# A change to a kernel

A Trainium2 kernel in raw Bass. Each change is traced through the code before it is run; then its result is given, and at the end why.

## The reference

~~~python
import numpy as np
import jax
import jax.numpy as jnp
def _softmax(x, axis=-1):
    return jax.nn.softmax(x, axis=axis)
def _gelu(x):
    return jax.nn.gelu(x, approximate=True)
def _silu(x):
    return jax.nn.silu(x)
def _sigmoid(x):
    return jax.nn.sigmoid(x)
def _layernorm(x, axis=-1, eps=1e-05):
    m = jnp.mean(x, axis=axis, keepdims=True)
    v = jnp.var(x, axis=axis, keepdims=True)
    return (x - m) / jnp.sqrt(v + eps)
def _scatter_add(tgt, idx, src, axis=0):
    return tgt.at[idx].add(src)
def _segment_sum(src, seg, n):
    return jax.ops.segment_sum(src, seg, n)
kernel_name = 'mk_gnn_ffn_d1_gnn_r32_8a2679'
def setup_inputs(seed: int=0):
    np.random.seed(seed)
    _w = jnp.asarray
    def _rec_inputs():
        import jax
        import jax.numpy as jnp
        _gk = jax.random.key(seed)
        x = -0.0002117 + 1 * jax.random.normal(jax.random.fold_in(_gk, 1), (3125, 256), jnp.float32)
        _s = jax.random.randint(jax.random.fold_in(_gk, 2), (25000,), 0, 3125, jnp.int32)
        _d = jax.random.randint(jax.random.fold_in(_gk, 3), (25000,), 0, 3125, jnp.int32)
        _loop = jnp.arange(3125, dtype=jnp.int32)
        src = jnp.concatenate([_s, _d, _loop])
        dst = jnp.concatenate([_d, _s, _loop])
        _o = jnp.argsort(dst, stable=True)
        src = src[_o]
        dst = dst[_o]
        return (x, src, dst)
    x, src, dst = _rec_inputs()
    def _L0_gnn_setup():
        import jax, jax.numpy as jnp
        import numpy as np
        key = jax.random.key(seed)
        k1, k2, k3 = jax.random.split(key, 3)
        N, E, D_IN, D_OUT = (3125, 100000, 256, 256)
        x = jax.random.normal(k1, (N, D_IN), dtype=jnp.float32)
        W = jax.random.normal(k2, (D_OUT, D_IN), dtype=jnp.float32) * (1.0 / np.sqrt(D_IN))
        edge_index = jax.random.randint(k3, (2, E), 0, N, dtype=jnp.int32)
        return {'x': x, 'W': W, 'edge_index': edge_index}
    _L0_gnn_all = _L0_gnn_setup()
    _L0_gnn_in = {k: v for k, v in _L0_gnn_all.items() if k in ('W',)}
    del _L0_gnn_all
    def _L0_ffn_setup():
        import jax, jax.numpy as jnp
        import numpy as np
        NUM_EXPERTS = 8
        TOP_K = 2
        B, S, D = (8, 256, 256)
        def _moe(tokens, router_w, w1, b1, w2, b2):
            N = tokens.shape[0]
            E = router_w.shape[0]
            logits = tokens.astype(jnp.float32) @ router_w.astype(jnp.float32).T
            probs = jax.nn.softmax(logits, axis=-1)
            rw, re = jax.lax.top_k(probs, TOP_K)
            if TOP_K > 1:
                rw = rw / jnp.maximum(rw.sum(-1, keepdims=True), 1e-12)
            rw = rw.astype(tokens.dtype)
            combine = jnp.zeros((N, E), tokens.dtype).at[jnp.arange(N)[:, None], re].set(rw)
            out = tokens
            for e in range(E):
                h = jax.nn.gelu(tokens @ w1[e] + b1[e], approximate=False)
                y = h @ w2[e] + b2[e]
                out = out + combine[:, e:e + 1] * y
            return out
        key = jax.random.key(seed)
        ks = jax.random.split(key, 4)
        scale = 1.0 / np.sqrt(D).astype(np.float32)
        return {'input_embeddings': jax.random.normal(ks[0], (B, S, D), jnp.float32), 'router_w': jax.random.normal(ks[1], (NUM_EXPERTS, D), jnp.float32) * scale, 'w1': jax.random.normal(ks[2], (NUM_EXPERTS, D, D), jnp.float32) * scale, 'b1': jnp.zeros((NUM_EXPERTS, D), jnp.float32), 'w2': jax.random.normal(ks[3], (NUM_EXPERTS, D, D), jnp.float32) * scale, 'b2': jnp.zeros((NUM_EXPERTS, D), jnp.float32)}
    _L0_ffn_all = _L0_ffn_setup()
    _L0_ffn_in = {k: v for k, v in _L0_ffn_all.items() if k in ('router_w', 'w1', 'b1', 'w2', 'b2')}
    del _L0_ffn_all
    return {'x': x, 'src': src, 'dst': dst, 'L0_gnn_W': _L0_gnn_in['W'], 'L0_ffn_router_w': _L0_ffn_in['router_w'], 'L0_ffn_w1': _L0_ffn_in['w1'], 'L0_ffn_b1': _L0_ffn_in['b1'], 'L0_ffn_w2': _L0_ffn_in['w2'], 'L0_ffn_b2': _L0_ffn_in['b2']}
def reference(x, src, dst, L0_gnn_W, L0_ffn_router_w, L0_ffn_w1, L0_ffn_b1, L0_ffn_w2, L0_ffn_b2):
    import jax
    import jax.numpy as jnp
    def _L0_gnn_ref(x, W, edge_index):
        import jax, jax.numpy as jnp
        import numpy as np
        N = x.shape[0]
        loops = jnp.arange(N, dtype=edge_index.dtype)
        src = jnp.concatenate([edge_index[0], loops])
        dst = jnp.concatenate([edge_index[1], loops])
        deg = jax.ops.segment_sum(jnp.ones_like(src, dtype=x.dtype), src, num_segments=N)
        deg_rsqrt = jax.lax.rsqrt(deg)
        vals = deg_rsqrt[src] * deg_rsqrt[dst]
        h = x @ W.T
        msgs = vals[:, None] * h[dst]
        out = jax.ops.segment_sum(msgs, src, num_segments=N)
        return out
    def _L0_ffn_ref(input_embeddings, router_w, w1, b1, w2, b2):
        import jax, jax.numpy as jnp
        import numpy as np
        NUM_EXPERTS = 8
        TOP_K = 2
        B, S, D = (8, 256, 256)
        def _moe(tokens, router_w, w1, b1, w2, b2):
            N = tokens.shape[0]
            E = router_w.shape[0]
            logits = tokens.astype(jnp.float32) @ router_w.astype(jnp.float32).T
            probs = jax.nn.softmax(logits, axis=-1)
            rw, re = jax.lax.top_k(probs, TOP_K)
            if TOP_K > 1:
                rw = rw / jnp.maximum(rw.sum(-1, keepdims=True), 1e-12)
            rw = rw.astype(tokens.dtype)
            combine = jnp.zeros((N, E), tokens.dtype).at[jnp.arange(N)[:, None], re].set(rw)
            out = tokens
            for e in range(E):
                h = jax.nn.gelu(tokens @ w1[e] + b1[e], approximate=False)
                y = h @ w2[e] + b2[e]
                out = out + combine[:, e:e + 1] * y
            return out
        b, s, d = input_embeddings.shape
        tokens = input_embeddings.reshape(b * s, d)
        return _moe(tokens, router_w, w1, b1, w2, b2).reshape(b, s, d)
    edge_index = jnp.stack([src, dst])
    x = x + _L0_gnn_ref(_layernorm(x, axis=-1), L0_gnn_W, edge_index)
    x = x + _L0_ffn_ref(_layernorm(x, axis=-1)[None], L0_ffn_router_w, L0_ffn_w1, L0_ffn_b1, L0_ffn_w2, L0_ffn_b2)[0]
    return x
_drawn_inputs = setup_inputs
def setup_inputs(seed=0):
    import zlib
    import numpy as np
    out = dict(_drawn_inputs(seed))
    spreads = {'L0_ffn_b1': (0.0, 0.33), 'L0_ffn_b2': (0.0, 0.1)}
    factors = {}
    for name, (base, spread) in spreads.items():
        noise = np.random.default_rng([zlib.crc32(name.encode()), seed]).standard_normal(out[name].shape)
        drawn = base * np.exp(spread * noise) if base else spread * noise
        out[name] = jnp.asarray(drawn.astype(out[name].dtype))
    for name, factor in factors.items():
        out[name] = (out[name] * factor).astype(out[name].dtype)
    return out
~~~

## The kernel

This version passes the check below. Parts that the changes do not touch are left out, as marked.

~~~python
import concourse.bass as bass
from concourse import mybir
from contextlib import ExitStack
F32 = mybir.dt.float32
F16 = mybir.dt.float16
BF16 = mybir.dt.bfloat16
I32 = mybir.dt.int32
U32 = mybir.dt.uint32
ALU = mybir.AluOpType
ACT = mybir.ActivationFunctionType
AXX = mybir.AxisListType.X
P = 128
def gnn_moe(nc, x, src, dst, W, router_w, w1, b1, w2, b2, out):
    N, D = x.shape
    E = src.shape[0]
    NE = router_w.shape[0]
    KD = D // P
    NT = -(-N // P)
    NP = NT * P
# ... lines 20 to 22 left out
    GPT = P // GROUP
    NG = NT * GPT
    J = 3
    WIN = J * P
    COLS = GROUP * NT
    BT = 5
    NB = NT // BT
    HG = NG // 2
    EC = 104
    EQ = 4
    NCH = EC * EQ
    EP = NCH * P
    TAB = EP + 4 * P
    PADNODE = NP
    PADVAL = float(PADNODE * NP + PADNODE)
# ... lines 38 to 44 stand in the diff
        def sb(name, shape, dt):
            return ctx.enter_context(nc.sbuf_tensor(name, shape, dt))
        def sem(name):
            return ctx.enter_context(nc.semaphore(name))
        X = sb("X", [P, NT, D], F32)
        identf = sb("identf", [P, P], F32)
        identh = sb("identh", [P, P], F16)
        WT = sb("WT", [P, KD, D], F32)
        rs = sb("rs", [P, NT], F32)
        rs2 = sb("rs2", [P, NT], F32)
# ... lines 55 to 60 stand in the diff
        wpow = sb("wpow", [1, 2], I32)
        deg = sb("deg", [P, NT], F32)
        stats = sb("stats", [P, NT, 6], F32)
# ... lines 64 to 68 left out
        xT = sb("xT", [P, 5, KD, P], F32)
        Wsb = xT[:, 0:KD, :, :].rearrange("p h k n -> p h (k n)")
        rw = xT[0:NE, KD, :, :].rearrange("p k n -> p (k n)")
        b1s = xT[0:NE, KD + 1, :, :].rearrange("p k n -> p (k n)")
        ARENA = 57600
        arena = sb("arena", [P, ARENA], F16)
        lowhot = arena[:, 0:P * NCH].rearrange("p (j c) -> p j c", c=NCH)
        AT = arena[:, 0:2 * NT * BT * P].rearrange("p (s a k c) -> p s a k c", s=2, a=NT, k=BT)
        o = 2 * NT * BT * P
        H = arena[:, o:o + 2 * NT * D].rearrange("p (s t d) -> p s t d", s=2, t=NT)
# ... lines 79 to 92 stand in the diff
        def lay(base, first, end):
            at = [first]
            def piece(rows, shape, dt):
                n = 1
                for d in shape:
                    n *= d
                size = n * (2 if dt == F16 else 4)
                v = base[0:rows, at[0] // 2:(at[0] + size) // 2]
                at[0] += size
                assert at[0] <= end
                v = v if dt == F16 else v.bitcast(dt)
                if len(shape) == 2:
                    v = v.rearrange("p (a b) -> p a b", b=shape[1])
                if len(shape) == 3:
                    v = v.rearrange("p (a b c) -> p a b c", b=shape[1], c=shape[2])
                return v
            return piece
# ... lines 110 to 119 left out
        lowh = early(P, [NCH], F16)
        highh = early(P, [NCH], F16)
        highhot = early(P, [NT, NCH], F16)
        cmpb = early(P, [NCH], F32)
# ... lines 124 to 131 stand in the diff
        lowwI = late(P, [J, NG], I32)
        keywI = late(P, [J, NG], I32)
        lowk = late(P, [J, NG], F32)
        key = late(P, [J, NG], F32)
        tail = lay(arena, 2 * P * NCH, 2 * ARENA)
        rowm = tail(1, [NCH], F32)
        rowp = tail(1, [NCH], F32)
        grow = tail(P, [2, P], F32)
# ... lines 140 to 146 stand in the diff
        comb = moe(P, [NT, NE], F32)
        top = moe(P, [NT, 8], F32)
        topf = moe(P, [NT, 2], F32)
# ... lines 150 to 158 stand in the diff
        chmax = sb("chmax", [EC, EQ], F32)
        thrg = sb("thrg", [P, 2], F32)
        thr = sb("thr", [P, 2], F32)
# ... lines 162 to 168 left out
        kwin = sb("kwin", [1, MAXR], F32)
        roundsI = sb("roundsI", [1, 1], I32)
        gbase = sb("gbase", [P, J, NG], F32)
# ... lines 172 to 178 stand in the diff
        iota8 = sb("iota8", [P, NT, NE], F32)
        lt3 = sb("lt3", [P, NT], F32)
        done = sb("done", [1, 1], F32)
        bank = [ctx.enter_context(nc.psum_tensor(f"bank{i}", [P, 512], F32)) for i in range(8)]
# ... lines 183 to 194 left out
        s_mb = sem("prefix_maxima_spread")
# ... lines 196 to 199 left out
        s_rounds = sem("rounds_ready")
# ... lines 201 to 209 left out
        s_xn = sem("normalised_rows_ready")
        s_tr = sem("row_transposes_in_psum")
        s_xT = sem("row_transposes_copied")
# ... lines 213 to 219 left out
        s_wb = sem("feature_range_scale_spread")
# ... lines 221 to 226 left out
        s_cnt = sem("counts_in_psum")
# ... lines 228 to 233 left out
        s_b1e = sem("pair_biases_ready")
        s_window = sem("window_starts_seen")
        s_lg1 = sem("tile_logits_in_psum")
        s_round_end = sem("round_done")
# ... lines 238 to 244 stand in the diff
        s_exd = sem("exponentials_ready")
        s_comb = sem("combine_ready")
        s_cT = sem("combine_transposes_in_psum")
# ... lines 248 to 254 stand in the diff
        s_yd = sem("expert_outputs_added")
        s_out = sem("outputs_written")
        block = ctx.enter_context(nc.Block())
        HR = 5
        CB = 2
        TB = 2
# ... lines 261 to 264 left out
        assert AB == BT == 5 and GPT == 8
        FREE_Y = 2 * BT
        HALFC = BT * P // 2
# ... lines 268 to 273 stand in the diff
        def row_slot(q):
            return bank[q][:, 0:D]
        def feat_slot(q):
            return bank[q][:, D:2 * D]
# ... lines 278 to 300 left out
        def _(sp):
# ... lines 302 to 304 left out
            for ten, dram in ((edst, dst), (esrc, src)):
# ... lines 306 to 308 left out
                sp.dma_start(ten[whole:whole + 1, 0:rest],
                             dram[whole * EQ * P:E].rearrange("(p c) -> p c", p=1)).then_inc(s_edges, 16)
            sp.dma_start(Wsb, W.rearrange("(h p) c -> p h c", p=P)).then_inc(s_w, 16)
            sp.dma_start(rw, router_w).then_inc(s_w, 16)
            sp.dma_start(b1s, b1).then_inc(s_w, 16)
# ... lines 314 to 317 left out
            sp.dma_start(X[0:cut, FULL, :], x[FULL * P:FULL * P + cut, :]).then_inc(s_x, 16)
            sp.dma_start(X[cut:TAIL, FULL, :], x[FULL * P + cut:N, :]).then_inc(s_x, 16)
            sp.wait_ge(s_val, 1)
            sp.wait_ge(s_const, 1)
# ... lines 322 to 339 stand in the diff
                             X[:, t:t + 6, :]).then_inc(s_out, 16)
            sp.wait_ge(s_yd, AR + NE * NT)
            sp.dma_start(out[FULL * P:FULL * P + cut, :], X[0:cut, FULL, :]).then_inc(s_out, 16)
            sp.dma_start(out[FULL * P + cut:N, :], X[cut:TAIL, FULL, :]).then_inc(s_out, 16)
            sp.wait_ge(s_out, 16 * (FULL // 6 + 2))
        @block.gpsimd
        def _(pool):
# ... lines 347 to 350 left out
            pool.memset(X[:, FULL, :], 0.0).then_inc(s_pad, 1)
            pool.sem_inc(s_hadd, HR)
            pool.sem_inc(s_aa, AR)
            pool.sem_inc(s_x2, HR)
            n = [0]
            def const(ins):
                n[0] += 1
                ins.then_inc(s_const, 1)
# ... lines 359 to 361 left out
            const(pool.memset(padrow[:], PADVAL))
            const(pool.memset(identf[:], 0.0))
            pool.wait_ge(s_const, n[0])
# ... lines 365 to 370 stand in the diff
            iota(kwin[:], [[WIN, MAXR]], 0)
            iota(keytabf[:], [[1, NT], [NT, GROUP]], 0)
            iota(gbase[:], [[0, J], [COLS, NG]], 0)
            iota(iota8[:], [[0, NT], [1, NE]], 0)
# ... lines 375 to 391 left out
            with pool.Fori(0, NT // 5) as i:
                for q in range(5):
                    t = i * 5 + q
                    pool.wait_ge(s_hself, t + 1 + HR)
                    xt = X[:, bass.ds(t, 1), :].rearrange("p o d -> p (o d)")
                    pool.tensor_tensor(xt, xt, hself[:, q, :], ALU.add).then_inc(s_hadd, 1)
            R = pool.value_load(roundsI[0:1, 0:1], min_val=1, max_val=MAXR)
            with pool.Fori(0, R) as r:
                pool.wait_ge(s_idx, r + 2)
                pool.wait_ge(s_wt, r + 1)
                pool.sem_inc(s_window, 1)
                gather_windows()
                with pool.Fori(0, NB) as b:
                    with pool.Fori(0, BT) as k:
                        for q in range(BT):
                            pool.wait_ge(s_ac, r * AGR + b * NT + k * BT + (q + AR + 1))
                            xt = X[:, bass.ds(k * BT + q, 1), :].rearrange("p o d -> p (o d)")
                            pool.tensor_tensor(xt, xt, aggs[:, q, :], ALU.add).then_inc(s_aa, 1)
            pool.wait_ge(s_wg, R * 32 + 32)
            pool.sem_inc(s_window, 1)
            pool.memset(done[:], 0.0).then_inc(s_round_end, 1)
# ... lines 413 to 420 stand in the diff
        def _(act):
            act.sem_inc(s_cc, CB)
            act.sem_inc(s_tc, TB)
# ... lines 424 to 429 stand in the diff
            act.activation(b1T[:], bank[6][:, 64:64 + KD * NE].rearrange("p (k n) -> p k n", k=KD),
                           ACT.Copy).then_inc(s_wTc, 1)
# ... lines 432 to 434 left out
            act.activation(deg[:], bank[7][:, 0:NT], ACT.Sqrt, bias=1.0).then_inc(s_sqrt, 1)
            def copy_rows(i, q):
                act.wait_ge(s_tr, i * 5 + (q + 1 + HR))
                act.activation(xT[:, q, :, :], row_slot(q).rearrange("p (k n) -> p k n", k=KD),
                               ACT.Copy).then_inc(s_xT, 1)
# ... lines 440 to 450 left out
            def step(r, k, bb, slot, ab, aslot):
                def aggregate(q):
# ... lines 453 to 456 left out
                    act.activation(aggs[:, q, :], half_slot(q), ACT.Copy,
                                   scale=rsdown[:, bass.ds(k * BT + q, 1)]).then_inc(s_ac, 1)
# ... lines 459 to 470 left out
                for b in range(BT):
# ... lines 472 to 474 left out
                    act.activation(AT[:, slot, b * AB:(b + 1) * AB, bass.ds(k, 1), :].rearrange("p a o c -> p a (o c)"),
                                   bank[2 + b % TB][:, :].bitcast(F16)[:, 0:AB * P].rearrange("p (a c) -> p a c", a=AB),
                                   ACT.Copy).then_inc(s_tc, 1)
                    if ab is not None and b in AFTER_BATCH:
                        aggregate(AFTER_BATCH[b])
            act.wait_ge(s_rounds, 1)
            R = act.value_load(roundsI[0:1, 0:1], min_val=1, max_val=MAXR)
# ... lines 482 to 484 left out
            act.activation(lt2[:], lt1[:], ACT.Sqrt).then_inc(s_std, 1)
            with act.Fori(0, NT // 5) as i:
# ... lines 487 to 516 stand in the diff
                ins.then_inc(s_v, 1)
                dve.wait_ge(s_v, count[0])
            dve.wait_ge(s_edges, 96)
            dve.tensor_copy(fdst[:], edst[:])
            link(dve.tensor_copy(fsrc[:], esrc[:]))
            dve.scalar_tensor_tensor(eval_[:], fdst[:], float(NP), fsrc[:], ALU.mult, ALU.add).then_inc(s_val, 1)
            dve.wait_ge(s_val, 1)
            dve.tensor_reduce(chmax[:], eval_[:].rearrange("p (q e) -> p q e", q=EQ), AXX, ALU.max).then_inc(s_val, 1)
# ... lines 525 to 530 left out
            dve.tensor_tensor_scan(rowp[:], rowm[:], rowm[:], 0.0, ALU.max, ALU.max).then_inc(s_mrow, 1)
            dve.wait_ge(s_mb, 1)
            dve.wait_ge(s_const, CONSTS)
            link(dve.tensor_scalar(thr[:], thrg[:], float(GROUP * NP), None, ALU.mult))
            for h in range(2):
                link(dve.tensor_scalar(cmpb[0:HG, :], bank[1][0:HG, 0:NCH], thr[0:HG, h:h + 1], None, ALU.is_lt))
                link(dve.tensor_reduce(cg[0:HG, h:h + 1], cmpb[0:HG, :], AXX, ALU.add))
            dve.tensor_copy(cgI[0:HG, :], cg[0:HG, :]).then_inc(s_cg, 1)
# ... lines 539 to 544 stand in the diff
            link(dve.tensor_scalar(highI[:], srcI[:], 7, None, ALU.arith_shift_right))
            dve.tensor_copy(lowh[:], lowI[:])
            link(dve.tensor_copy(highh[:], highI[:]))
            with dve.Fori(0, NT // 5) as i:
                for u in range(5):
                    j = i * 5 + u
                    dve.tensor_scalar(highhot[:, bass.ds(j, 1), :].rearrange("p o c -> p (o c)"), highh[:],
                                      iotaf[:, bass.ds(j, 1)], None, ALU.is_equal).then_inc(s_hots, 1)
# ... lines 553 to 610 left out
            def normalise(base, i, q):
                t = i * 5 + q
                dve.wait_ge(s_tr, base * NT + t + 1)
                if base:
                    dve.wait_ge(s_x2, t + 1)
                xt = X[:, bass.ds(t, 1), :].rearrange("p o d -> p (o d)")
                dve.tensor_scalar(xn[:, q, :], xt, mean[:, bass.ds(t, 1)], rstd[:, bass.ds(t, 1)],
                                  ALU.subtract, ALU.mult).then_inc(s_xn, 1)
# ... lines 619 to 640 left out
            R = dve.value_load(roundsI[0:1, 0:1], min_val=1, max_val=MAXR)
            KR = 3
            with dve.Fori(0, R) as r:
# ... lines 644 to 655 left out
                dve.tensor_tensor(key[:], keywI[:], gbase[:], ALU.subtract).then_inc(s_key, 1)
                dve.wait_ge(s_sqrt, 1)
                dve.wait_ge(s_key, r + 1)
                with dve.Fori(0, NT) as t:
                    for g in range(GPT):
                        col = t * GPT + g
                        dve.wait_ge(s_cnt, r * NG + t * GPT + (g + 1))
                        for j in range(J):
                            dve.tensor_scalar(hotlow[:, g % RING, j, :], iotah[:], lowk[:, j, bass.ds(col, 1)],
                                              None, ALU.is_equal)
# ... lines 666 to 676 stand in the diff
            wide8 = lambda a: a.unsqueeze(2).to_broadcast([P, NT, NE])
            dve.tensor_tensor(logits[:], logits[:], wide8(rowr[:]), ALU.subtract).then_inc(s_ex, 1)
            dve.wait_ge(s_exd, 1)
            link(dve.tensor_reduce(rowr[:], probs[:], AXX, ALU.add))
            link(dve.reciprocal(lt1[:], rowr[:]))
            link(dve.tensor_tensor(probs[:], probs[:], wide8(lt1[:]), ALU.mult))
            for t in range(NT):
                last = dve.max(top[:, t, :], probs[:, t, :])
            link(last)
            for t in range(NT):
                last = dve.max_index(topi[:, t, :], top[:, t, :], probs[:, t, :])
            link(last)
            link(dve.tensor_copy(topf[:], topi[:, :, 0:2]))
            link(dve.tensor_tensor(lt1[:], top[:, :, 0], top[:, :, 1], ALU.add))
            link(dve.tensor_scalar(lt2[:], lt1[:], 1e-12, None, ALU.max))
            dve.reciprocal(rowr[:], lt2[:])
            dve.tensor_tensor(hot1[:], iota8[:], wide8(topf[:, :, 0]), ALU.is_equal)
# ... lines 694 to 719 stand in the diff
            pe.sem_inc(s_cnt, RING)
            pe.sem_inc(s_tr, HR)
            pe.sem_inc(s_y, FREE_Y)
            pe.wait_ge(s_const, CONSTS)
            pe.wait_ge(s_val, 2)
            for q in range(EQ):
                last = mm(bank[0][0:1, q * EC:(q + 1) * EC], chmax[:, q:q + 1], identf[0:EC, 0:EC], start=True, stop=True)
            last.then_inc(s_row, 1)
            for q in range(EQ):
# ... lines 729 to 735 stand in the diff
                    pe.transpose(bank[5][:, k * D + h * P:k * D + (h + 1) * P], Wsb[:, h, k * P:(k + 1) * P], identf[:])
            for k in range(KD):
                pe.transpose(bank[6][:, k * NE:(k + 1) * NE], rw[:, k * P:(k + 1) * P], identf[0:NE, 0:NE])
                last = pe.transpose(bank[6][:, 64 + k * NE:64 + (k + 1) * NE], b1s[:, k * P:(k + 1) * P], identf[0:NE, 0:NE])
            last.then_inc(s_wT, 1)
            pe.wait_ge(s_wmax, 2)
            for m in range(2):
# ... lines 743 to 749 stand in the diff
            for n, col in enumerate((fdst[:, EQ * P - 1:EQ * P], fdst[:, 0:1], unsorted[:])):
                last = mm(bank[0][0:1, NG + n * EC:NG + (n + 1) * EC], col, identf[0:EC, 0:EC], start=True, stop=True)
            last.then_inc(s_strow, 1)
# ... lines 753 to 756 left out
            mm(bank[7][:, 0:NT], zerosh[:], zerosh[:, 0:NT], start=False, stop=True).then_inc(s_deg, 1)
            def transpose_rows(base, i, q):
                pe.wait_ge(s_xn, base * NT + i * 5 + (q + 1))
                for k in range(KD):
                    last = pe.transpose(row_slot(q)[:, k * P:(k + 1) * P], xn[:, q, k * P:(k + 1) * P], identf[:])
# ... lines 762 to 765 left out
            def features(i, q):
                pe.wait_ge(s_xT, i * 5 + (q + 1))
                for k in range(KD):
                    last = mm(feat_slot(q), xT[:, q, k, :], WT[:, k, :], start=(k == 0), stop=(k == KD - 1))
# ... lines 770 to 774 left out
            def step(r, k, bb, slot, ab, aslot):
# ... lines 776 to 802 left out
                for b in range(BT):
                    n = r * TPR + bb * NT + k * BT + (b + 1)
                    pe.wait_ge(s_tc, n + (1 if b == 0 else 0))
                    for u in range(AB):
                        last = pe.transpose(bank[2 + b % TB][:, :].bitcast(F16)[:, u * P:(u + 1) * P],
# ... lines 808 to 812 left out
            R = pe.value_load(roundsI[0:1, 0:1], min_val=1, max_val=MAXR)
            with pe.Fori(0, R) as r:
                pe.wait_ge(s_wg, r * 32 + 32)
                pe.wait_ge(s_tc, r * TPR + TB)
                for j in range(J):
                    for h in range(2):
                        c = (j % 2) * NG + h * HG
                        last = pe.transpose(bank[2 + j // 2][:, c:c + HG], wrows[0:HG, h, j * P:(j + 1) * P],
                                            identf[0:HG, 0:HG])
                last.then_inc(s_wt, 1)
                blocks(pe, r, step)
            def route(i, q):
                pe.wait_ge(s_xT, NT + i * 5 + (q + 1))
                for k in range(KD):
# ... lines 827 to 832 stand in the diff
                for q in range(1, 5):
# ... lines 834 to 878 stand in the diff
    import concourse.bacc as _bacc
    from concourse import mybir as _mybir
# ... lines 881 to 892 left out
~~~

## The check

Each version is built for the chip and then run in the instruction-level simulator with its race detector on. The run must end, and the outputs must be finite and agree with the reference within bounds. A version can fail by a data race, a semaphore race, a deadlock, NaN or inf, wrong values, a read of memory that it has not written, or a refusal by the build. The simulator fills memory that was never written with NaN and refuses most reads of bytes that still belong to an earlier tile.

## Change 1, to the kernel above

~~~diff
--- before.py
+++ after.py
@@ -38,7 +38,7 @@
     MAXR = -(-EP // WIN)
     RING = 4
     EPS = 1e-5
-    CONSTS = 14
+    CONSTS = 15
     assert NT % BT == 0 and NB % 2 == 1 and EP >= E and KD == 2 and NT * P == NP
     ctx = ExitStack()
     with ctx:
@@ -55,6 +55,12 @@
         rsup = sb("rsup", [P, NT], F32)
         rsdown = sb("rsdown", [P, NT], F32)
         wmax = sb("wmax", [P, 2], F32)
+        emax = sb("emax", [P, 2, 2 * NE], F32)
+        etop = sb("etop", [2 * NE, 4], F32)
+        eexp = sb("eexp", [2 * NE, 2], I32)
+        epow = sb("epow", [2 * NE, 4], I32)
+        ediag = sb("ediag", [2 * NE, 4, 2 * NE], F32)
+        bmax = sb("bmax", [2 * NE, 2], F32)
         scaleb = sb("scaleb", [P, 2], F32)
         wtop = sb("wtop", [1, 4], F32)
         wexp = sb("wexp", [1, 1], I32)
@@ -79,14 +85,15 @@
         o += 2 * NT * D
         CNT = arena[:, o:o + NT * P].rearrange("p (a d) -> p a d", a=NT)
         assert o + NT * P <= ARENA and P * NCH <= ARENA
-        x2T = arena[:, 0:2 * KD * NP].bitcast(F32).rearrange("p (k n) -> p k n", k=KD)
-        o = 2 * KD * NP
-        hid = arena[:, o:o + 2 * 2 * KD * BT * P].bitcast(F32).rearrange("p (s k n) -> p s k n", s=2, k=KD)
-        o += 2 * 2 * KD * BT * P
-        w1s = arena[:, o:o + 2 * 2 * KD * D].bitcast(F32).rearrange("p (s k n) -> p s k n", s=2, k=KD)
-        o += 2 * 2 * KD * D
-        w2s = arena[:, o:o + 2 * 2 * KD * D].bitcast(F32).rearrange("p (s k n) -> p s k n", s=2, k=KD)
-        assert o + 2 * 2 * KD * D <= ARENA
+        taken = [0]
+        def half(parts, cols):
+            taken[0] += parts * cols
+            return arena[:, taken[0] - parts * cols:taken[0]]
+        x2 = half(2 * KD, NP).rearrange("p (s k n) -> p s k n", s=2, k=KD)
+        hid = half(4 * KD, BT * P).rearrange("p (s m k n) -> p s m k n", s=2, m=2, k=KD)
+        hidf = half(2 * 4, BT * P // 2).bitcast(F32).rearrange("p (u n) -> p u n", u=4)
+        wparts = half(2 * 2 * 2 * KD, D).rearrange("p (m s o w) -> p m s o w", m=2, s=2, o=2)
+        MOE = 2 * taken[0]
         wrows = sb("wrows", [P, 2, WIN], F32)
         SECOND = 43600
         second = sb("second", [P, SECOND // 2], F16)
@@ -124,8 +131,11 @@
         keytabf = early(P, [NT, GROUP], F32)
         kcmp = early(1, [MAXR], F32)
         late = lay(second, 0, SECOND)
+        aggs = late(P, [5, D], F32)
+        wf = second[:, 5 * D * 2:5 * D * 2 + 2 * NE * 2 * KD * D].bitcast(F32).rearrange(
+            "p (e o w) -> p e o w", e=NE, o=2)
+        assert (5 * D + NE * 2 * KD * D) * 4 <= SECOND
         hself = late(P, [5, D], F32)
-        aggs = late(P, [5, D], F32)
         hotlow = late(P, [RING, J, P], F16)
         hotkey = late(P, [RING, J, COLS], F16)
         winI = late(P, [J, NG], I32)
@@ -140,7 +150,7 @@
         gscan = tail(P, [2, P], F32)
         bound = tail(1, [NG + 3 * EC], F32)
         diff = tail(1, [NG], F32)
-        moe = lay(arena, 2 * (2 * KD * NP + 2 * 2 * KD * BT * P + 8 * KD * D), 2 * ARENA)
+        moe = lay(arena, MOE, 2 * ARENA)
         b2s = moe(NE, [D], F32)
         logits = moe(P, [NT, NE], F32)
         probs = moe(P, [NT, NE], F32)
@@ -150,9 +160,15 @@
         rowr = moe(P, [NT], F32)
         hot1 = moe(P, [NT, NE], F32)
         hot2 = moe(P, [NT, NE], F32)
-        cring = moe(P, [5, NE], F32)
-        cT = moe(NE, [5 * P], F32)
+        combs = moe(P, [NT, NE], F32)
+        cT = moe(NE, [NT * P], F32)
         b1e = moe(P, [2, KD], F32)
+        spread = moe(P, [4, 2 * NE], F32)
+        gdown = moe(P, [NE], F32)
+        ydown = moe(P, [NE], F32)
+        hup = moe(P, [2, 1], F32)
+        gel = moe(P, [2, 1], F32)
+        wup = moe(P, [2, 2], F32)
         topi = moe(P, [NT, 8], U32)
         padrow = sb("padrow", [1, TAB - EP], F32)
         unsorted = sb("unsorted", [EC, 1], F32)
@@ -172,7 +188,7 @@
         keytab = sb("keytab", [P, NT, GROUP], F16)
         iotaf = sb("iotaf", [P, P], F32)
         iotah = sb("iotah", [P, P], F16)
-        ones = sb("ones", [1, P], F32)
+        ones = sb("ones", [2 * NE, P], F32)
         zerosh = sb("zerosh", [P, P], F16)
         rwT = sb("rwT", [P, KD, NE], F32)
         b1T = sb("b1T", [P, KD, NE], F32)
@@ -238,7 +254,6 @@
         s_vr = sem("vector_chain_in_rounds")
         s_stat = sem("tile_statistics_done")
         s_x2 = sem("normalised_rows_kept")
-        s_cring = sem("combine_rows_ready")
         s_lg = sem("logits_in_psum")
         s_lgc = sem("logits_copied")
         s_ex = sem("shifted_logits_ready")
@@ -248,7 +263,18 @@
         s_cTc = sem("combine_transposes_copied")
         s_bias = sem("bias_terms_in_psum")
         s_biasd = sem("bias_terms_added")
-        s_ew = [sem(f"expert_weights_loaded{i}") for i in range(2)]
+        s_ew = sem("expert_weights_loaded")
+        s_emax = sem("largest_expert_weights_ready")
+        s_erow = sem("largest_expert_weights_in_psum")
+        s_epow = sem("powers_of_two_ready")
+        s_espread = sem("powers_of_two_in_psum")
+        s_es = sem("powers_of_two_copied")
+        s_whi = sem("first_weight_parts_ready")
+        s_wlo = sem("second_weight_parts_ready")
+        s_xhi = sem("first_row_parts_ready")
+        s_xlo = sem("second_row_parts_ready")
+        s_hhi = sem("first_hidden_parts_ready")
+        s_hlo = sem("second_hidden_parts_ready")
         s_hid = sem("hidden_in_psum")
         s_gelu = sem("hidden_ready")
         s_y = sem("expert_outputs_in_psum")
@@ -268,6 +294,10 @@
         AFTER_GROUP = {3: 0, 5: 1, 7: 2}
         AFTER_BATCH = {1: 3, 3: 4}
         EARLIER = [4, 0, 0, 0, 1]
+        XUP = float(1 << 11)
+        CTB = -(-NT // 4)
+        YB = -(-NT // 2)
+        EXPO1 = float(127 + 15 + 126)
         EXPO = float(127 + 15 + 126 - (D.bit_length() - 1))
         def half_slot(q):
             return bank[4 + q % 4][:, 0:D]
@@ -322,18 +352,15 @@
             tab = edge_table.rearrange("n o -> (n o)")
             sp.dma_start(tab[0:EP].rearrange("(p c) -> p c", c=EQ * P), eval_[:]).then_inc(s_table, 16)
             sp.dma_start(tab[EP:TAB].rearrange("(p c) -> p c", p=1), padrow[:]).then_inc(s_table, 16)
-            def load_expert(e, slot):
-                for ten, dram in ((w1s, w1), (w2s, w2)):
-                    sp.dma_start(ten[:, slot, :, :], dram[bass.ds(e, 1), :, :].rearrange(
-                        "o (k p) c -> p (o k) c", p=P)).then_inc(s_ew[slot], 16)
+            sp.wait_ge(s_rounds, 1)
+            R = sp.value_load(roundsI[0:1, 0:1], min_val=1, max_val=MAXR)
+            sp.wait_ge(s_round_end, 1)
+            with sp.Fori(0, NE) as e:
+                for o, dram in enumerate((w1, w2)):
+                    sp.dma_start(wf[:, bass.ds(e, 1), o, :].rearrange("p a (k c) -> p (a k) c", k=KD),
+                                 dram[bass.ds(e, 1), :, :].rearrange("a (k p) c -> p (a k) c", p=P)).then_inc(s_ew, 16)
             sp.wait_ge(s_round_end, 1)
             sp.dma_start(b2s[:], b2).then_inc(s_b2, 16)
-            load_expert(0, 0)
-            load_expert(1, 1)
-            with sp.Fori(1, NE // 2) as i:
-                for slot in range(2):
-                    sp.wait_ge(s_y, FREE_Y + (i - 1) * (2 * NT) + (slot + 1) * NT)
-                    load_expert(i * 2 + slot, slot)
             for t in range(0, FULL, 6):
                 sp.wait_ge(s_yd, AR + (NE - 1) * NT + t + 6)
                 sp.dma_start(out[t * P:(t + 6) * P, :].rearrange("(t p) c -> p t c", p=P),
@@ -365,6 +392,7 @@
             const(pool.affine_select(out=identf[:], in_=identf[:], compare_op=ALU.not_equal, fill=1.0,
                                      base=0, pattern=[[-1, P]], channel_multiplier=1))
             const(pool.memset(ones[:], 1.0))
+            const(pool.memset(bmax[:], 0.0))
             const(pool.memset(zerosh[:], 0.0))
             iota(iotaf[:], [[1, P]], 0)
             iota(thrg[:], [[HG, 2]], 1)
@@ -413,8 +441,7 @@
             with pool.Fori(0, NT // 5) as i:
                 for q in range(5):
                     t = i * 5 + q
-                    pool.wait_ge(s_xT, NT + t + 1)
-                    pool.tensor_copy(x2T[:, :, bass.ds(t * P, P)], xT[:, q, :, :])
+                    pool.wait_ge(s_xn, NT + t + 1)
                     xt = X[:, bass.ds(t, 1), :].rearrange("p o d -> p (o d)")
                     pool.tensor_tensor(xt, xt, xn[:, q, :], ALU.add).then_inc(s_x2, 1)
         @block.scalar
@@ -424,6 +451,7 @@
             act.sem_inc(s_ac, AR)
             act.sem_inc(s_gelu, 4)
             act.sem_inc(s_hself, HR)
+            act.sem_inc(s_xhi, HR)
             act.wait_ge(s_wT, 1)
             act.activation(WT[:], bank[5][:, :].rearrange("p (k n) -> p k n", k=KD), ACT.Copy).then_inc(s_wTc, 1)
             act.activation(rwT[:], bank[6][:, 0:KD * NE].rearrange("p (k n) -> p k n", k=KD), ACT.Copy).then_inc(s_wTc, 1)
@@ -487,30 +515,63 @@
                 for q in range(5):
                     t = i * 5 + q
                     act.wait_ge(s_tr, NT + t + 1 + HR)
-                    act.wait_ge(s_x2, t + 1)
+                    act.wait_ge(s_xlo, t + 1)
                     act.activation(xT[:, q, :, :], row_slot(q).rearrange("p (k n) -> p k n", k=KD),
                                    ACT.Copy).then_inc(s_xT, 1)
+                    act.activation(x2[:, 0, :, bass.ds(t * P, P)], row_slot(q).rearrange("p (k n) -> p k n", k=KD),
+                                   ACT.Copy, scale=XUP).then_inc(s_xhi, 1)
             act.wait_ge(s_ex, 1)
             act.activation(probs[:], logits[:], ACT.Exp).then_inc(s_exd, 1)
-            with act.Fori(0, NT // 5) as i:
-                act.wait_ge(s_cT, i + 1)
-                act.activation(cT[:, 0:3 * P], bank[5][0:NE, 0:3 * P], ACT.Copy)
-                act.activation(cT[:, 3 * P:5 * P], bank[6][0:NE, 0:2 * P], ACT.Copy).then_inc(s_cTc, 1)
-            with act.Fori(0, NE // 2) as i:
-                act.wait_ge(s_gelu, i * (8 * NB) + 4)
-                act.activation(b1e[:], b1T[:, :, bass.ds(i * 2, 2)].rearrange("p f e -> p e f"), ACT.Copy).then_inc(s_b1e, 1)
-                act.wait_ge(s_b1e, i + 1)
+            def split_weights(e, slot):
+                act.activation(b1e[:, slot, :], b1T[:, :, bass.ds(e, 1)].rearrange("p f e -> p (f e)"),
+                               ACT.Copy).then_inc(s_b1e, 1)
+                act.activation(hup[:, slot, :], spread[:, 1, bass.ds(e, 1)], ACT.Copy).then_inc(s_b1e, 1)
+                act.activation(gel[:, slot, :], gdown[:, bass.ds(e, 1)], ACT.Copy).then_inc(s_b1e, 1)
+                for o in range(2):
+                    act.activation(wup[:, slot, o:o + 1], spread[:, 0, bass.ds(e + o * NE, 1)], ACT.Copy).then_inc(s_b1e, 1)
+                act.wait_ge(s_b1e, e * 5 + 5)
+                for o in range(2):
+                    act.activation(wparts[:, slot, 0, o, :], wf[:, bass.ds(e, 1), o, :].rearrange("p a w -> p (a w)"),
+                                   ACT.Copy, scale=wup[:, slot, o:o + 1]).then_inc(s_whi, 1)
+            act.wait_ge(s_es, 1)
+            act.wait_ge(s_ew, 16 * 2 * NE)
+            split_weights(0, 0)
+            for b in range(CTB):
+                act.wait_ge(s_cT, b + 1)
+                n = min(4, NT - 4 * b) * P
+                act.activation(cT[:, b * 4 * P:b * 4 * P + n], bank[b][0:NE, 0:n], ACT.Copy).then_inc(s_cTc, 1)
+            def expert_pair(i, last_pair):
                 for m in range(2 * NB):
+                    def first_part(u):
+                        f, th = u // 2, u % 2
+                        act.wait_ge(s_gelu, i * (8 * NB) + (m * 4 + u + 1 + 4))
+                        act.activation(hid[:, 0, m % 2, f, th * HALFC:(th + 1) * HALFC], hidf[:, u, :],
+                                       ACT.Copy, scale=hup[:, m // NB, :]).then_inc(s_hhi, 1)
+                    if m % NB == 0:
+                        act.wait_ge(s_wlo, i * 4 + (m // NB * 2 + 2))
                     act.wait_ge(s_y, i * (2 * NT) + (m * BT + BT))
                     for u in range(4):
                         act.wait_ge(s_hid, i * (8 * NB) + (m * 4 + u + 1))
-                        f, th = u // 2, u % 2
-                        act.activation(hid[:, m % 2, f, th * HALFC:(th + 1) * HALFC], bank[u][:, 0:HALFC],
-                                       ACT.Gelu, bias=b1e[:, m // NB, f:f + 1]).then_inc(s_gelu, 1)
+                        act.wait_ge(s_hlo, i * (8 * NB) + (m * 4 + u + 1))
+                        act.activation(hidf[:, u, :], bank[u][:, 0:HALFC], ACT.Gelu,
+                                       bias=b1e[:, m // NB, u // 2:u // 2 + 1],
+                                       scale=gel[:, m // NB, :]).then_inc(s_gelu, 1)
+                        if u:
+                            first_part(u - 1)
+                    first_part(3)
+                    if m == 1:
+                        split_weights(i * 2 + 1, 1)
+                    if m == NB + 1 and not last_pair:
+                        split_weights(i * 2 + 2, 0)
+            with act.Fori(0, NE // 2 - 1) as i:
+                expert_pair(i, False)
+            expert_pair(NE // 2 - 1, True)
         @block.vector
         def _(dve):
             dve.sem_inc(s_yd, AR)
             dve.sem_inc(s_hc, HR)
+            dve.sem_inc(s_xlo, HR)
+            dve.sem_inc(s_hlo, 4)
             count = [0]
             def link(ins):
                 count[0] += 1
@@ -539,6 +600,10 @@
             dve.wait_ge(s_w, 48)
             dve.tensor_reduce(wmax[:, 0:1], Wsb.rearrange("p h c -> p (h c)"), AXX, ALU.max).then_inc(s_wmax, 1)
             dve.tensor_reduce(wmax[:, 1:2], Wsb.rearrange("p h c -> p (h c)"), AXX, ALU.min).then_inc(s_wmax, 1)
+            dve.tensor_reduce(bmax[0:NE, 0:1], b1s, AXX, ALU.max)
+            link(dve.tensor_reduce(bmax[0:NE, 1:2], b1s, AXX, ALU.min))
+            link(dve.tensor_scalar(bmax[0:NE, 1:2], bmax[0:NE, 1:2], -1.0, None, ALU.mult))
+            link(dve.tensor_tensor(bmax[0:NE, 0:1], bmax[0:NE, 0:1], bmax[0:NE, 1:2], ALU.max))
             dve.wait_ge(s_srcT, 1)
             link(dve.tensor_copy(srcI[:], bank[2][:, 0:NCH]))
             dve.tensor_scalar(lowI[:], srcI[:], P - 1, None, ALU.bitwise_and)
@@ -666,11 +731,46 @@
                             last = dve.tensor_scalar(hotkey[:, g % RING, j, :], keytab[:].rearrange("p a d -> p (a d)"),
                                                      key[:, j, bass.ds(col, 1)], None, ALU.is_equal)
                         last.then_inc(s_hot, 1)
+            dve.wait_ge(s_ew, 16 * 2 * NE)
+            for o in range(2):
+                dve.tensor_reduce(emax[:, 0, o * NE:(o + 1) * NE], wf[:, :, o, :], AXX, ALU.max)
+                last = dve.tensor_reduce(emax[:, 1, o * NE:(o + 1) * NE], wf[:, :, o, :], AXX, ALU.min)
+            link(last)
+            link(dve.tensor_scalar(emax[:, 1, :], emax[:, 1, :], -1.0, None, ALU.mult))
+            dve.tensor_tensor(emax[:, 0, :], emax[:, 0, :], emax[:, 1, :], ALU.max).then_inc(s_emax, 1)
+            dve.wait_ge(s_erow, 1)
+            link(dve.tensor_reduce(etop[:, 0:1], bank[3][0:2 * NE, 0:P], AXX, ALU.max))
+            link(dve.scalar_tensor_tensor(etop[:, 1:2], etop[:, 0:1], float(D), bmax[:, 0:1], ALU.mult, ALU.add))
+            link(dve.tensor_scalar(eexp[:], etop[:, 0:2].bitcast(I32), 23, None, ALU.arith_shift_right))
+            link(dve.tensor_copy(etop[:, 2:4], eexp[:]))
+            link(dve.tensor_scalar(etop[:, 2:4], etop[:, 2:4], -1.0, EXPO1, ALU.mult, ALU.add))
+            link(dve.tensor_scalar(etop[:, 0:2], etop[:, 2:4], 253.0, float(1 << 23), ALU.min, ALU.mult))
+            link(dve.tensor_scalar(etop[:, 2:4], etop[:, 0:2], -1.0, 254.0 * (1 << 23), ALU.mult, ALU.add))
+            link(dve.tensor_copy(epow[:], etop[:]))
+            for c in range(4):
+                last = dve.tensor_scalar(ediag[:, c, :], identf[0:2 * NE, 0:2 * NE], epow[:, c:c + 1].bitcast(F32),
+                                         None, ALU.mult)
+            last.then_inc(s_epow, 1)
             dve.wait_ge(s_round_end, 1)
             layernorm(1)
-            with dve.Fori(0, NT // 5) as i:
+            def second_part(i, q):
+                t = i * 5 + q
+                dve.wait_ge(s_xhi, t + 1 + HR)
+                dve.scalar_tensor_tensor(x2[:, 1, :, bass.ds(t * P, P)], xT[:, q, :, :], XUP,
+                                         x2[:, 0, :, bass.ds(t * P, P)], ALU.mult, ALU.subtract).then_inc(s_xlo, 1)
+            for q in range(5):
+                normalise(1, 0, q)
+            with dve.Fori(0, NT // 5 - 1) as i:
                 for q in range(5):
-                    normalise(1, i, q)
+                    second_part(i, q)
+                    normalise(1, i + 1, q)
+            for q in range(5):
+                second_part(NT // 5 - 1, q)
+            dve.wait_ge(s_espread, 1)
+            link(dve.tensor_copy(spread[:], bank[2][:, 0:4 * 2 * NE].rearrange("p (c e) -> p c e", c=4)))
+            dve.tensor_tensor(ydown[:], spread[:, 3, 0:NE], spread[:, 2, NE:2 * NE], ALU.mult)
+            dve.tensor_scalar(gdown[:], spread[:, 2, 0:NE], 1.0 / XUP, None, ALU.mult).then_inc(s_es, 1)
+            dve.wait_ge(s_es, 1)
             dve.wait_ge(s_lg, 1)
             link(dve.tensor_copy(logits[:], bank[7][:, 0:NT * NE].rearrange("p (t e) -> p t e", t=NT)))
             link(dve.tensor_reduce(rowr[:], logits[:], AXX, ALU.max))
@@ -694,26 +794,48 @@
             link(dve.tensor_tensor(hot2[:], iota8[:], wide8(topf[:, :, 1]), ALU.is_equal))
             link(dve.tensor_tensor(hot1[:], hot1[:], hot2[:], ALU.add))
             link(dve.tensor_tensor(hot1[:], hot1[:], probs[:], ALU.mult))
-            link(dve.tensor_tensor(comb[:], hot1[:], wide8(rowr[:]), ALU.mult))
+            dve.tensor_tensor(comb[:], hot1[:], wide8(rowr[:]), ALU.mult).then_inc(s_comb, 1)
+            dve.wait_ge(s_comb, 1)
+            dve.tensor_tensor(combs[:], comb[:], ydown[:].unsqueeze(1).to_broadcast([P, NT, NE]), ALU.mult)
+            def second_weights(e, slot):
+                for o in range(2):
+                    dve.wait_ge(s_whi, e * 2 + (o + 1))
+                    dve.scalar_tensor_tensor(wparts[:, slot, 1, o, :], wf[:, bass.ds(e, 1), o, :].rearrange("p a w -> p (a w)"),
+                                             wup[:, slot, o:o + 1], wparts[:, slot, 0, o, :],
+                                             ALU.mult, ALU.subtract).then_inc(s_wlo, 1)
+            second_weights(0, 0)
             dve.wait_ge(s_x2, NT + HR)
-            with dve.Fori(0, NT // 5) as i:
-                for q in range(5):
-                    ins = dve.tensor_copy(cring[:, q, :], comb[:, bass.ds(i * 5 + q, 1), :].rearrange("p o e -> p (o e)"))
-                ins.then_inc(s_cring, 1)
-                for q in range(5):
-                    t = i * 5 + q
-                    dve.wait_ge(s_bias, t + 1)
-                    xt = X[:, bass.ds(t, 1), :].rearrange("p o d -> p (o d)")
-                    dve.tensor_tensor(xt, xt, row_slot(q), ALU.add).then_inc(s_biasd, 1)
-            dve.wait_ge(s_biasd, NT)
-            with dve.Fori(0, NE // 2) as i:
+            for b in range(YB):
+                dve.wait_ge(s_bias, b + 1)
+                n = min(2, NT - 2 * b)
+                dve.tensor_tensor(X[:, 2 * b:2 * b + n, :], X[:, 2 * b:2 * b + n, :],
+                                  bank[b % 7][:, 0:n * D].rearrange("p (t d) -> p t d", d=D), ALU.add).then_inc(s_biasd, 1)
+            dve.wait_ge(s_biasd, YB)
+            def expert_pair(i, last_pair):
+                def second_hidden(m):
+                    for u in range(4):
+                        f, th = u // 2, u % 2
+                        dve.wait_ge(s_hhi, i * (8 * NB) + (m * 4 + u + 1))
+                        part = hid[:, :, m % 2, f, th * HALFC:(th + 1) * HALFC]
+                        dve.scalar_tensor_tensor(part[:, 1, :], hidf[:, u, :], hup[:, m // NB, :], part[:, 0, :],
+                                                 ALU.mult, ALU.subtract).then_inc(s_hlo, 1)
+                second_hidden(0)
                 for m in range(2 * NB):
+                    if m == 1:
+                        second_weights(i * 2 + 1, 1)
+                    if m == NB + 1 and not last_pair:
+                        second_weights(i * 2 + 2, 0)
+                    if m + 1 < 2 * NB:
+                        second_hidden(m + 1)
                     for q in range(BT):
                         dve.wait_ge(s_y, i * (2 * NT) + (m * BT + q + 1 + FREE_Y))
                         t = (m % NB) * BT + q
                         dve.scalar_tensor_tensor(X[:, t, :], half_slot(q),
-                                                 comb[:, t, bass.ds(i * 2 + m // NB, 1)], X[:, t, :],
+                                                 combs[:, t, bass.ds(i * 2 + m // NB, 1)], X[:, t, :],
                                                  ALU.mult, ALU.add).then_inc(s_yd, 1)
+            with dve.Fori(0, NE // 2 - 1) as i:
+                expert_pair(i, False)
+            expert_pair(NE // 2 - 1, True)
         @block.tensor
         def _(pe):
             mm = pe.matmul
@@ -729,7 +851,7 @@
                 last = pe.transpose(bank[2][:, q * EC:(q + 1) * EC], fsrc[:, q * P:(q + 1) * P], identf[0:EC, 0:EC])
             last.then_inc(s_srcT, 1)
             pe.wait_ge(s_mrow, 1)
-            mm(bank[1][:, 0:NCH], ones[:], rowp[:], start=True, stop=True).then_inc(s_mb, 1)
+            mm(bank[1][:, 0:NCH], ones[0:1, :], rowp[:], start=True, stop=True).then_inc(s_mb, 1)
             pe.wait_ge(s_w, 48)
             for k in range(KD):
                 for h in range(KD):
@@ -743,7 +865,7 @@
                 last = mm(bank[3][0:1, m * P:(m + 1) * P], wmax[:, m:m + 1], identf[:], start=True, stop=True)
             last.then_inc(s_wrow, 1)
             pe.wait_ge(s_ws, 1)
-            mm(bank[4][:, 0:2], ones[:], wpow[:].bitcast(F32), start=True, stop=True).then_inc(s_wb, 1)
+            mm(bank[4][:, 0:2], ones[0:1, :], wpow[:].bitcast(F32), start=True, stop=True).then_inc(s_wb, 1)
             pe.wait_ge(s_start, 1)
             for h in range(2):
                 mm(bank[0][0:1, h * HG:(h + 1) * HG], start[0:HG, h:h + 1], identf[0:HG, 0:HG], start=True, stop=True)
@@ -827,6 +949,11 @@
                     last = mm(bank[7][:, bass.ds(i * (5 * NE) + q * NE, NE)], xT[:, q, k, :], rwT[:, k, :],
                               start=(k == 0), stop=(k == KD - 1))
                 last.then_inc(s_lg1, 1)
+            pe.wait_ge(s_emax, 1)
+            mm(bank[3][0:2 * NE, 0:P], emax[:, 0, :], identf[:], start=True, stop=True).then_inc(s_erow, 1)
+            pe.wait_ge(s_epow, 1)
+            mm(bank[2][:, 0:8 * NE], ones[:], ediag[:].rearrange("p c e -> p (c e)"),
+               start=True, stop=True).then_inc(s_espread, 1)
             pe.wait_ge(s_round_end, 1)
             with pe.Fori(0, NT // 5) as i:
                 transpose_rows(1, i, 0)
@@ -834,45 +961,57 @@
                     transpose_rows(1, i, q)
                     route(i, q - 1)
                 route(i, 4)
-            mm(bank[6][:, 0:8], zerosh[:], zerosh[:, 0:8], start=True, stop=True).then_inc(s_lg, 1)
+            mm(bank[5][:, 0:8], zerosh[:], zerosh[:, 0:8], start=True, stop=True).then_inc(s_lg, 1)
+            pe.wait_ge(s_comb, 1)
+            for t in range(NT):
+                last = pe.transpose(bank[t // 4][0:NE, t % 4 * P:(t % 4 + 1) * P], comb[:, t, :], identf[:])
+                if t % 4 == 3 or t == NT - 1:
+                    last.then_inc(s_cT, 1)
             pe.wait_ge(s_b2, 16)
-            with pe.Fori(0, NT // 5) as i:
-                pe.wait_ge(s_cring, i + 1)
-                for q in range(5):
-                    b, c = (5, q * P) if q < 3 else (6, (q - 3) * P)
-                    last = pe.transpose(bank[b][0:NE, c:c + P], cring[:, q, :], identf[:])
-                last.then_inc(s_cT, 1)
-                pe.wait_ge(s_cTc, i + 1)
-                for q in range(5):
-                    mm(row_slot(q), cT[:, q * P:(q + 1) * P], b2s[:], start=True, stop=True).then_inc(s_bias, 1)
+            for b in range(YB):
+                if b < 7:
+                    pe.wait_ge(s_cTc, CTB if b == 0 else CTB)
+                else:
+                    pe.wait_ge(s_biasd, b - 6)
+                for t in range(2 * b, min(2 * b + 2, NT)):
+                    last = mm(bank[b % 7][:, t % 2 * D:(t % 2 + 1) * D], cT[:, t * P:(t + 1) * P], b2s[:],
+                              start=True, stop=True)
+                last.then_inc(s_bias, 1)
+            PARTS = ((0, 0), (0, 1), (1, 0))
             def hidden(i, m):
                 slot, c = m // NB, m % NB
                 if c == 0:
-                    pe.wait_ge(s_ew[slot], i * 32 + 32)
+                    pe.wait_ge(s_wlo, i * 4 + (slot * 2 + 2))
                 for u in range(4):
                     f, th = u // 2, u % 2
                     pe.wait_ge(s_gelu, i * (8 * NB) + (m * 4 + u + 1))
                     for k in range(KD):
-                        last = mm(bank[u][:, 0:HALFC], w1s[:, slot, k, f * P:(f + 1) * P],
-                                  x2T[:, k, c * BT * P + th * HALFC:c * BT * P + (th + 1) * HALFC],
-                                  start=(k == 0), stop=(k == KD - 1))
+                        for a, (sw, sx) in enumerate(PARTS):
+                            last = mm(bank[u][:, 0:HALFC],
+                                      wparts[:, slot, sw, 0, k * D + f * P:k * D + (f + 1) * P],
+                                      x2[:, sx, k, c * BT * P + th * HALFC:c * BT * P + (th + 1) * HALFC],
+                                      start=(k == 0 and a == 0), stop=(k == KD - 1 and a == 2))
                     last.then_inc(s_hid, 1)
             def outputs(i, m):
                 slot = m // NB
-                pe.wait_ge(s_gelu, i * (8 * NB) + (m * 4 + 4 + 4))
+                pe.wait_ge(s_hlo, i * (8 * NB) + (m * 4 + 4 + 4))
                 for q in range(BT):
                     pe.wait_ge(s_yd, i * (2 * NT) + (m * BT + q + 1 + EARLIER[q]))
                     for k in range(KD):
-                        last = mm(half_slot(q), hid[:, m % 2, k, q * P:(q + 1) * P], w2s[:, slot, k, :],
-                                  start=(k == 0), stop=(k == KD - 1))
+                        for a, (sh, sw) in enumerate(PARTS):
+                            last = mm(half_slot(q), hid[:, sh, m % 2, k, q * P:(q + 1) * P],
+                                      wparts[:, slot, sw, 1, k * D:(k + 1) * D],
+                                      start=(k == 0 and a == 0), stop=(k == KD - 1 and a == 2))
                     last.then_inc(s_y, 1)
-            pe.wait_ge(s_biasd, NT)
-            with pe.Fori(0, NE // 2) as i:
+            def expert_pair(i):
                 hidden(i, 0)
                 for m in range(2 * NB):
                     if m + 1 < 2 * NB:
                         hidden(i, m + 1)
                     outputs(i, m)
+            pe.wait_ge(s_biasd, YB)
+            with pe.Fori(0, NE // 2) as i:
+                expert_pair(i)
 _INS = ["x", "src", "dst", "L0_gnn_W", "L0_ffn_router_w", "L0_ffn_w1", "L0_ffn_b1", "L0_ffn_w2", "L0_ffn_b2"]
 def kernel(**inputs):
     import numpy as _np
~~~

### Trace

Step 1. Hunks in order.
- `CONSTS` goes from 14 to 15, with one new `const(pool.memset(bmax...))`.
- New SBUF tensors: `emax, etop, eexp, epow, ediag, bmax`.
- The arena becomes f16 halves `x2`, `hid`, f32 `hidf`, `wparts`; `moe` starts at `MOE`.
- In `second`, `aggs` moves ahead of `hself`, and `wf` (all expert weights in f32) follows `aggs`.
- `moe` gains `combs, spread, gdown, ydown, hup, gel, wup` and a wider `cT`; `cring` goes. `ones` becomes [16, P].
- Semaphores: `s_cring` and the `s_ew` pair go; `s_ew, s_emax, s_erow, s_epow, s_espread, s_es, s_whi, s_wlo, s_xhi, s_xlo, s_hhi, s_hlo` come.
- SP loads 16 weight blocks after `s_round_end`.
- Pool no longer copies `xT`; it waits on `s_xn`.
- ACT makes first parts, weight splits and Gelu. DVE makes powers of two, second parts, `combs` and the bias adds. PE writes banks 3 and 2 for the scales, then the transposes, bias and three-part matmuls.

Step 2. Space and shapes. NT=25, NP=3200, KD=2, NE=8, BT=NB=5. Halves taken: 12800 + 5120 + 2560 + 4096 = 24576, so `MOE` is 49152 B; the new pieces add about 14 KB, far below 115200. `wf` ends at (1280 + 8192)*4 = 37888 B, under 43600. The one added constant matches the count of 15.

Step 3. Do the weight loads overwrite live data in `second`? SP waits `s_round_end`, which Pool raises after its last `s_ac` wait and `s_wg >= R*32+32`. `aggs` lies at bytes 0 to 5120, outside `wf`. The last `hotlow`/`hotkey` feed counts that precede the last aggregate. `hself` now sits at 5120 to 10240; which early pieces it covers is in lines left out, so that stays open. `s_ew` totals 16*2*8 = 256 and is waited only at 256, so partial DMA counts cannot mislead.

Step 4. The powers of two. Rows 0 to 15 hold max|w1[e]|, then max|w2[e]|. With a maximum near 0.25 the biased exponent is 125; 268-125 = 143 gives 2^16, so the scaled value stays below 2^15 and fits f16. Column 1 is 256*max + |b|max, a bound for the hidden value, since normalised rows have sum|x| at most 256. Columns 2 and 3 are the inverses, 254 minus the exponent. `bmax` rows 8 to 15 come from the Pool memset, which the earlier `dve.wait_ge(s_const, CONSTS)` covers. `b1s` in `xT` is read before any `xT` copy, because those depend on later DVE work. The arithmetic is sound.

Step 5. Where do the powers go? PE issues `mm(bank[2][:, 0:8 * NE], ones[:], ediag...)` with `s_espread`, writing bank 2 columns 0 to 63. PE then goes through `pe.wait_ge(s_round_end, 1)` (already met) into the loop of `transpose_rows(1, i, q)`. That writes `row_slot(q)[:, k * P:(k + 1) * P]`, and `row_slot(q)` is `bank[q][:, 0:D]`. For q=2 it is bank 2, columns 0 to 255, which contain columns 0 to 63. Does DVE copy the powers out first?

Step 6. DVE order after `s_epow`: wait `s_round_end`, `layernorm(1)`, `normalise(1, 0, q)`, then the `second_part`/`normalise` loop, then the five last `second_part`, and only then `dve.wait_ge(s_espread, 1)` and `tensor_copy(spread[:], bank[2][:, 0:4 * 2 * NE]...)`. First trip: `normalise(1,0,2)` raises `s_xn`, PE transposes tile 2 into bank 2. Last trip: tile 22 (i=4, q=2) goes there too, and `second_part(4,2)` needs its `s_xhi`, so it has surely landed before the copy. PE does not wait for the copy anywhere before those transposes; `s_es` comes after it and only ACT and DVE wait on it. So `spread` always receives normalised features of rows 0 to 63 of tile 22, never the powers.

Step 7. Would a detector call this a race instead? The copy follows the last transpose through `s_tr`, ACT's read, `s_xhi` and the DVE wait. The matmul of powers and the transposes are both on PE, whose matmuls the Trainium skill's PSUM page says land in issue order. After tile 22 bank 2 is next written by the `cT` transposes, behind `s_comb`, later on DVE than the copy. Everything is ordered; the bytes were written; only the contents are wrong.

Step 8. What follows numerically? `wup`, `hup`, `gdown`, `ydown` become unrelated values of about unit size, differing per partition. The up and down factors no longer cancel: hidden inputs are w*x multiplied by two random numbers, one varying with the contraction partition. Weights times a few and rows times 2048 remain finite in f16, and Gelu of a modest value times `hup` is finite. Tile 22 holds real rows, so no NaN. Routing uses `xT` and `rwT`, hence `comb` and the b2 terms are right, but each expert output is unrelated to the reference, at a size comparable with the expected term.

Step 9. Remaining orders. `row_slot(q)` is read twice by ACT; the next transpose needs `s_xn`, whose `normalise` follows `second_part` of the tile five earlier, which waited `s_xhi`: closed. `xT` reuse: ACT waits `s_xlo >= t+1`, with 5 preset, so tile t-5 is done; PE's routes for the slot precede the transpose counted in `s_tr`. Pool's add into X waits `s_xn`, after the DVE read of that tile.

Step 10. Expert loop. `split_weights(i*2+1, 1)` after m=1: ACT has seen `s_y >= i*50+10`, 10 of it preset, so the earlier pair's outputs finished reading slot 1. At m=6, `s_y` less 10 is i*50+25, so slot 0's outputs are finished. `s_b1e` rises five per expert, matching `e * 5 + 5`. PE `hidden(i,5)` needs `s_wlo` i*4+4, which DVE supplies at its m=1 after ACT's m=1 split; ACT's m=1 needs `s_hlo` only through m=0, so no cycle appears. Bias banks: b>=7 waits `s_biasd >= b-6`, freeing bank b-7.

Step 11. Weighing. The overwritten powers in bank 2 occur on every schedule and are fully ordered, so the run should end with finite, wrong outputs. The unseen `hself` overlap is only a possible race and ranks below. Forecast: wrong values.

Verdict before the run: it gives wrong values (chance of passing: 4 in 100).

### Result

The version gave wrong values.

~~~text
output 0 (3125, 256): relative error 3.213e-01 (under 2e-2 is asked for); farthest at (1325, 16): -9.576830863952637 for 0.779383659362793
~~~

## Trying a fix

Steps 5 and 6 name the fault: the relative error 3.213e-01, worst at (1325, 16) with -9.576830863952637 for 0.779383659362793, comes from `spread` holding transposed rows. The copy must precede the first `normalise(1, 0, q)`, because `s_xn` then holds every transpose behind it.

~~~diff
--- before.py
+++ after.py
@@ -753,4 +753,6 @@
             last.then_inc(s_epow, 1)
             dve.wait_ge(s_round_end, 1)
+            dve.wait_ge(s_espread, 1)
+            link(dve.tensor_copy(spread[:], bank[2][:, 0:4 * 2 * NE].rearrange("p (c e) -> p c e", c=4)))
             layernorm(1)
             def second_part(i, q):
@@ -767,6 +769,4 @@
             for q in range(5):
                 second_part(NT // 5 - 1, q)
-            dve.wait_ge(s_espread, 1)
-            link(dve.tensor_copy(spread[:], bank[2][:, 0:4 * 2 * NE].rearrange("p (c e) -> p c e", c=4)))
             dve.tensor_tensor(ydown[:], spread[:, 3, 0:NE], spread[:, 2, NE:2 * NE], ALU.mult)
             dve.tensor_scalar(gdown[:], spread[:, 2, 0:NE], 1.0 / XUP, None, ALU.mult).then_inc(s_es, 1)
~~~

`link` finishes the copy before any second `normalise` raises `s_xn`, so no later transpose can reach bank 2 first. PE needs only `s_emax` and `s_epow`, both raised earlier, so the wait adds no cycle. `spread` now lands in the arena before `layernorm(1)`, after `s_round_end`, when the rounds' arena views are likely dead. The scales cancel on paper; a hidden numeric slip in the split parts is the remaining risk. A pass is expected. Chance of passing: 88 in 100.

The patched version passed the check.

The pass confirms that copying `spread` ahead of `layernorm(1)` cures the fault; the patched version was not run on a chip. The try asks for more than is needed where it says that the copy must precede the first `normalise(1, 0, q)`: tiles 0 and 1 are transposed into banks 0 and 1, so a copy finished before `normalise(1, 0, 2)` raises `s_xn` would also come in time. It gives up one overlap: DVE now waits for the matmul of the powers before its statistics, not after its row loop. That the arena views are "likely dead" by then was a guess at left-out lines; the pass raises no objection to it, but proves it for the check only.

## Why change 1 failed

The deciding rule comes from the code: a result in PSUM must be read before its bytes are written again, and that next write must be ordered after the read. Accesses that are ordered, and so free of a race, may still stand in the wrong order. Nothing protected these lines before, since the powers and their copy are new in the change. A chip would be harmed too: the Trainium skill's PSUM page says that PE's writes land in issue order.

The trace in hindsight. Steps 5 and 6 decided it, by the true cause, and step 7 rightly ruled out a race. Recounted: 24576 halves, `MOE` 49152 B, `wf` end 37888 B, `s_ew` 256, exponent 143, five `s_b1e` per expert all hold. One detail of step 8 is false: `gdown` is not of about unit size, because the code multiplies it by `1.0 / XUP`, that is 1/2048, which offsets the `XUP` on the rows; the step's conclusion stands. Step 3 left open which early pieces lie under `hself`, because of left-out lines; the patched version keeps that layout and passed, which settles it for the simulator only. The patched version also keeps the expert loop and bias waits of step 10, which found no cycle. Step 8's estimate of the error's size was a guess, and the message bears out finite wrong values.

To carry over. When a result is left in PSUM where later instructions also write, find the reader's place in its own queue and check that the first write over the same bytes is ordered after that read; full ordering without a race does not show that the right bytes are read.
